# Windowed aggregation block: per-row gather prefetch on GpSimd, with index preparation separated from the other per-half preparation on the vector engine

A Trainium2 kernel in raw Bass, reviewed for correctness before it was run.

## The reference

~~~python
import numpy as np
import jax
import jax.numpy as jnp
def _softmax(x, axis=-1):
    return jax.nn.softmax(x, axis=axis)
def _gelu(x):
    return jax.nn.gelu(x, approximate=True)
def _silu(x):
    return jax.nn.silu(x)
def _sigmoid(x):
    return jax.nn.sigmoid(x)
def _layernorm(x, axis=-1, eps=1e-05):
    m = jnp.mean(x, axis=axis, keepdims=True)
    v = jnp.var(x, axis=axis, keepdims=True)
    return (x - m) / jnp.sqrt(v + eps)
def _scatter_add(tgt, idx, src, axis=0):
    return tgt.at[idx].add(src)
def _segment_sum(src, seg, n):
    return jax.ops.segment_sum(src, seg, n)
kernel_name = 'mk_gps_d1_gnn_r8_841c73'
def setup_inputs(seed: int=0):
    np.random.seed(seed)
    _w = jnp.asarray
    def _rec_inputs():
        import jax
        import jax.numpy as jnp
        _gk = jax.random.key(seed)
        x = -0.0006008 + 1.001 * jax.random.normal(jax.random.fold_in(_gk, 1), (6250, 256), jnp.float32)
        src = jax.random.randint(jax.random.fold_in(_gk, 2), (100000,), 0, 6250, jnp.int32)
        dst = jax.random.randint(jax.random.fold_in(_gk, 3), (100000,), 0, 6250, jnp.int32)
        _o = jnp.argsort(dst, stable=True)
        src = src[_o]
        dst = dst[_o]
        return (x, src, dst)
    x, src, dst = _rec_inputs()
    def _L0_gnn_setup():
        import jax, jax.numpy as jnp
        import numpy as np
        N_NODES = 1250
        N_EDGES = 40000
        D_IN = 256
        D_OUT = 256
        NEG_SLOPE = 0.2
        key = jax.random.key(seed)
        ks = jax.random.split(key, 8)
        feature = jax.random.normal(ks[0], (N_NODES, D_IN), dtype=jnp.float32)
        src = jax.random.randint(ks[1], (N_EDGES,), 0, N_NODES, dtype=jnp.int32)
        dst = jax.random.randint(ks[2], (N_EDGES,), 0, N_NODES, dtype=jnp.int32)
        s = 1.0 / np.sqrt(D_IN)
        W_s = jax.random.normal(ks[3], (D_OUT, D_IN), dtype=jnp.float32) * s
        W_t = jax.random.normal(ks[4], (D_OUT, D_IN), dtype=jnp.float32) * s
        W_attn = jax.random.normal(ks[5], (1, D_OUT), dtype=jnp.float32) * (1.0 / np.sqrt(D_OUT))
        W_fc = jax.random.normal(ks[6], (D_OUT, D_IN), dtype=jnp.float32) * s
        b_fc = jnp.zeros((D_OUT,), dtype=jnp.float32)
        return {'feature': feature, 'src': src, 'dst': dst, 'W_s': W_s, 'W_t': W_t, 'W_attn': W_attn, 'W_fc': W_fc, 'b_fc': b_fc}
    _L0_gnn_all = _L0_gnn_setup()
    _L0_gnn_in = {k: v for k, v in _L0_gnn_all.items() if k in ('W_s', 'W_t', 'W_attn', 'W_fc', 'b_fc')}
    del _L0_gnn_all
    def _L0_mix_setup():
        import jax, jax.numpy as jnp
        import numpy as np
        HEADS, DIM_HEAD = (8, 64)
        EPS = 1e-05
        def instance_norm(t):
            mu = jnp.mean(t, axis=-1, keepdims=True)
            var = jnp.mean((t - mu) ** 2, axis=-1, keepdims=True)
            return (t - mu) * jax.lax.rsqrt(var + EPS)
        key = jax.random.key(seed)
        k1, k2, k3, k4 = jax.random.split(key, 4)
        B, N, D = (8, 1024, 256)
        inner = HEADS * DIM_HEAD
        x = jax.random.normal(k1, (B, N, D), jnp.float32)
        w_qkv = jax.random.normal(k2, (3 * inner, D), jnp.float32) / np.sqrt(D).astype(np.float32)
        w_out = jax.random.normal(k3, (D, inner), jnp.float32) / np.sqrt(inner).astype(np.float32)
        b_out = 0.01 * jax.random.normal(k4, (D,), jnp.float32)
        return {'x': x, 'w_qkv': w_qkv, 'w_out': w_out, 'b_out': b_out}
    _L0_mix_all = _L0_mix_setup()
    _L0_mix_in = {k: v for k, v in _L0_mix_all.items() if k in ('w_qkv', 'w_out', 'b_out')}
    del _L0_mix_all
    def _L0_ffn_setup():
        import math
        import jax, jax.numpy as jnp
        import numpy as np
        CAPACITY_FACTOR = 1.25
        key = jax.random.key(seed)
        ks = jax.random.split(key, 5)
        B, L, D, F, E = (8, 1024, 256, 1024, 8)
        h = jax.random.normal(ks[0], (B, L, D), dtype=jnp.float32)
        gate_w = jax.random.normal(ks[1], (D, E), dtype=jnp.float32) * 0.02
        gate_b = jnp.zeros((E,), dtype=jnp.float32)
        w1 = jax.random.normal(ks[2], (E, D, F), dtype=jnp.float32) * (1.0 / math.sqrt(D))
        b1 = jnp.zeros((E, F), dtype=jnp.float32)
        w2 = jax.random.normal(ks[3], (E, F, D), dtype=jnp.float32) * (1.0 / math.sqrt(F))
        b2 = jnp.zeros((E, D), dtype=jnp.float32)
        return {'h': h, 'gate_w': gate_w, 'gate_b': gate_b, 'w1': w1, 'b1': b1, 'w2': w2, 'b2': b2}
    _L0_ffn_all = _L0_ffn_setup()
    _L0_ffn_in = {k: v for k, v in _L0_ffn_all.items() if k in ('gate_w', 'gate_b', 'w1', 'b1', 'w2', 'b2')}
    del _L0_ffn_all
    return {'x': x, 'src': src, 'dst': dst, 'L0_gnn_W_s': _L0_gnn_in['W_s'], 'L0_gnn_W_t': _L0_gnn_in['W_t'], 'L0_gnn_W_attn': _L0_gnn_in['W_attn'], 'L0_gnn_W_fc': _L0_gnn_in['W_fc'], 'L0_gnn_b_fc': _L0_gnn_in['b_fc'], 'L0_mix_w_qkv': _L0_mix_in['w_qkv'], 'L0_mix_w_out': _L0_mix_in['w_out'], 'L0_mix_b_out': _L0_mix_in['b_out'], 'L0_ffn_gate_w': _L0_ffn_in['gate_w'], 'L0_ffn_gate_b': _L0_ffn_in['gate_b'], 'L0_ffn_w1': _L0_ffn_in['w1'], 'L0_ffn_b1': _L0_ffn_in['b1'], 'L0_ffn_w2': _L0_ffn_in['w2'], 'L0_ffn_b2': _L0_ffn_in['b2']}
def reference(x, src, dst, L0_gnn_W_s, L0_gnn_W_t, L0_gnn_W_attn, L0_gnn_W_fc, L0_gnn_b_fc, L0_mix_w_qkv, L0_mix_w_out, L0_mix_b_out, L0_ffn_gate_w, L0_ffn_gate_b, L0_ffn_w1, L0_ffn_b1, L0_ffn_w2, L0_ffn_b2):
    import jax
    import jax.numpy as jnp
    def _L0_gnn_ref(feature, src, dst, W_s, W_t, W_attn, W_fc, b_fc):
        import jax, jax.numpy as jnp
        import numpy as np
        N_NODES = 1250
        N_EDGES = 40000
        D_IN = 256
        D_OUT = 256
        NEG_SLOPE = 0.2
        n = feature.shape[0]
        proj_s = feature @ W_s.T
        proj_t = feature @ W_t.T
        z = proj_s[src] + proj_t[dst]
        z = jnp.where(z >= 0, z, NEG_SLOPE * z)
        e = (z @ W_attn.T)[:, 0]
        m = jax.ops.segment_max(e, src, num_segments=n)
        m = jnp.where(jnp.isfinite(m), m, 0.0)
        e_exp = jnp.exp(e - m[src])
        denom = jax.ops.segment_sum(e_exp, src, num_segments=n)
        alpha = e_exp / denom[src]
        msg = feature[src] * alpha[:, None]
        agg = jax.ops.segment_sum(msg, dst, num_segments=n)
        return agg @ W_fc.T + b_fc
    def _L0_mix_ref(x, w_qkv, w_out, b_out):
        import jax, jax.numpy as jnp
        import numpy as np
        HEADS, DIM_HEAD = (8, 64)
        EPS = 1e-05
        def instance_norm(t):
            mu = jnp.mean(t, axis=-1, keepdims=True)
            var = jnp.mean((t - mu) ** 2, axis=-1, keepdims=True)
            return (t - mu) * jax.lax.rsqrt(var + EPS)
        B, N, _ = x.shape
        H, Dh = (HEADS, DIM_HEAD)
        qkv = jnp.einsum('bnd,ed->bne', x, w_qkv)
        q, k, v = jnp.split(qkv, 3, axis=-1)
        def to_heads(t):
            return t.reshape(B, N, H, Dh).transpose(0, 2, 1, 3)
        q, k, v = (to_heads(q), to_heads(k), to_heads(v))
        k = instance_norm(k)
        v = instance_norm(v)
        dots = jnp.einsum('bhnd,bhne->bhde', k, v)
        out = jnp.einsum('bhnd,bhde->bhne', q, dots) / N
        out = out.transpose(0, 2, 1, 3).reshape(B, N, H * Dh)
        return jnp.einsum('bne,de->bnd', out, w_out) + b_out
    def _L0_ffn_ref(h, gate_w, gate_b, w1, b1, w2, b2):
        import math
        import jax, jax.numpy as jnp
        import numpy as np
        CAPACITY_FACTOR = 1.25
        B, L, D = h.shape
        E = gate_w.shape[1]
        T = B * L
        C = max(1, math.ceil(CAPACITY_FACTOR * T / E))
        x = h.reshape(T, D)
        logits = x @ gate_w + gate_b
        probs = jax.nn.softmax(logits, axis=-1)
        idx = jnp.argmax(probs, axis=-1)
        prb = jnp.take_along_axis(probs, idx[:, None], axis=1)[:, 0]
        one_hot = jax.nn.one_hot(idx, E, dtype=jnp.float32)
        pos = (jnp.cumsum(one_hot, axis=0) * one_hot).sum(-1).astype(jnp.int32) - 1
        kept = pos < C
        pos_safe = jnp.where(kept, pos, C)
        buf = jnp.zeros((E, C, D), dtype=h.dtype).at[idx, pos_safe].set(x, mode='drop')
        hmid = jax.nn.relu(jnp.einsum('ecd,edf->ecf', buf, w1) + b1[:, None, :])
        ybuf = jnp.einsum('ecf,efd->ecd', hmid, w2) + b2[:, None, :]
        pos_g = jnp.minimum(pos, C - 1)
        y_tok = ybuf[idx, pos_g] * (prb * kept)[:, None]
        y = y_tok.reshape(B, L, D)
        y = jnp.nan_to_num(y, nan=0.0, posinf=10000.0, neginf=-10000.0)
        return y
    xn = _layernorm(x, axis=-1)
    x = x + _L0_gnn_ref(xn, src, dst, L0_gnn_W_s, L0_gnn_W_t, L0_gnn_W_attn, L0_gnn_W_fc, L0_gnn_b_fc) + _L0_mix_ref(xn[None], L0_mix_w_qkv, L0_mix_w_out, L0_mix_b_out)[0]
    x = x + _L0_ffn_ref(_layernorm(x, axis=-1)[None], L0_ffn_gate_w, L0_ffn_gate_b, L0_ffn_w1, L0_ffn_b1, L0_ffn_w2, L0_ffn_b2)[0]
    return x
_drawn_inputs = setup_inputs
def setup_inputs(seed=0):
    import zlib
    import numpy as np
    out = dict(_drawn_inputs(seed))
    spreads = {'L0_gnn_b_fc': (0.0, 0.1),
     'L0_ffn_gate_b': (0.0, 0.1),
     'L0_ffn_b1': (0.0, 0.723),
     'L0_ffn_b2': (0.0, 0.51)}
    factors = {'L0_mix_b_out': 4.961}
    for name, (base, spread) in spreads.items():
        noise = np.random.default_rng([zlib.crc32(name.encode()), seed]).standard_normal(out[name].shape)
        drawn = base * np.exp(spread * noise) if base else spread * noise
        out[name] = jnp.asarray(drawn.astype(out[name].dtype))
    for name, factor in factors.items():
        out[name] = (out[name] * factor).astype(out[name].dtype)
    return out
~~~

## The kernel before

This version passed the check below.

Parts that the change does not touch are left out, as marked.

~~~python
import concourse.bass as bass
from concourse import mybir
from contextlib import ExitStack
F32 = mybir.dt.float32
I32 = mybir.dt.int32
ALU = mybir.AluOpType
ACT = mybir.ActivationFunctionType
AX = mybir.AxisListType
P = 128
FLOAT_MAX = 3.4028234663852886e38
BIG = 1.0e30
LN_EPS = 1e-5
SLOPE = 0.2
class Steps:
    def __init__(self, eng, sem):
        self.eng, self.sem, self.base, self.n = eng, sem, 0, 0
    def enter(self, i, first, per_pass):
        self.start, self.per_pass = self.base + self.n, per_pass
        self.base, self.n = self.start + (i - first) * per_pass, 0
    def leave(self, passes):
        assert self.n == self.per_pass, (self.n, self.per_pass)
        self.base, self.n = self.start + passes * self.per_pass, 0
# ... lines 23 to 25 left out
    def wait(self, but=0):
        self.eng.wait_ge(self.sem, self.base + self.n - but)
    def hold(self, past):
        hold(self.eng, self.sem, self.base + self.n, past)
    def then(self, ins):
# ... lines 31 to 38 left out
RSQRT_STEPS = 10
def wait(eng, sem, value):
    if not isinstance(value, int) or value > 0:
        eng.wait_ge(sem, value)
def hold(eng, sem, value, held):
    if not isinstance(value, int) or value > 0:
        eng.wait_ge(sem, value)
        eng.sem_inc(held, 1)
def at(v, t):
    if isinstance(t, int):
        return v[:, t, :]
    return v[:, bass.ds(t, 1), :].rearrange("p a c -> p (a c)")
def span(t, n):
    return slice(t, t + n) if isinstance(t, int) else bass.ds(t, n)
def graph_transformer_kernel(nc, x, src, dst, W_s, W_t, W_attn, W_fc, b_fc, w_qkv, w_out, b_out,
                             gate_w, gate_b, w1, b1, w2, b2, out):
    N, D = x.shape
    E = src.shape[0]
    NT = (N + P - 1) // P
    NP = NT * P
    TAIL = N - (NT - 1) * P
    PAD_NODE = NP - 1
    HALF = 8
    PASS = 2 * HALF
    PASSES = (E + P * PASS - 1) // (P * PASS)
    ET = PASSES * PASS
    HALVES = 2 * PASSES
    EC = ET + PASS
    FULL_B = E // (P * P)
    FULL_T = E // P - FULL_B * P
    REST = E % P
    ZW = D + 2
    HEADS, DH = 8, 64
    INNER = HEADS * DH
    PAIRS = INNER // P
    NE, _, F = w1.shape
    FT = F // P
    CAP = max(1, -(-5 * N // (4 * NE)))
    CT = (CAP + P - 1) // P
    SLOTS = CT * P
    DC = D // P
    TABW = 3 * NT
    ROWW = D + 2
    ACCS = 4
    ACC_ROWS = NP + P
    assert DC == 2 and NT == PASSES
    proj_s = nc.dram_tensor("proj_s", (NP, ZW), F32, kind="Internal").ap()
    proj_t = nc.dram_tensor("proj_t", (NP, ZW), F32, kind="Internal").ap()
    node_rows = nc.dram_tensor("node_rows", (NP, ROWW), F32, kind="Internal").ap()
    edge_rows = nc.dram_tensor("edge_rows", (2, ET * P), F32, kind="Internal").ap()
    acc = [nc.dram_tensor(f"acc{a}", (ACC_ROWS, D), F32, kind="Internal").ap() for a in range(ACCS)]
    moe_in = nc.dram_tensor("moe_in", (NE * SLOTS + NP, D), F32, kind="Internal").ap()
    moe_out = nc.dram_tensor("moe_out", (NE * SLOTS, D), F32, kind="Internal").ap()
    with ExitStack() as ctx:
        def sb(name, shape, dt=F32):
            return ctx.enter_context(nc.sbuf_tensor(name, shape, dt))
        def sem(name):
            return ctx.enter_context(nc.semaphore(name))
        s_held = sem("held")
        psum = ctx.enter_context(nc.psum_tensor("psum", [P, 8, 512], F32))
# ... lines 99 to 184 left out
        LOADS = 12
# ... lines 186 to 189 left out
        FIRST = len(jobs)
# ... lines 191 to 196 left out
        GROUPS = len(jobs) // 4
        dve = Steps(nc.vector, s_dve)
        with nc.Block() as block:
# ... lines 200 to 252 left out
            def _(v):
# ... lines 254 to 329 left out
                dve.then(v.tensor_tensor(misfit[0:HALVES, :], extremes[0:HALVES, 1:2], extremes[0:HALVES, 0:1], ALU.subtract))
                v.tensor_scalar(misfit[0:HALVES, :], misfit[0:HALVES, :], P - 0.5, None, ALU.is_gt).then_inc(s_ends, 1)
                v.tensor_scalar(diagonal[0:HALVES, :], ident[0:HALVES, 0:HALVES], extremes[0:HALVES, 0:1], None, ALU.mult).then_inc(s_ends, 1)
                v.wait_ge(s_base, 1)
                dve.done(v.memset(win_rows[:, HALVES:], 0))
# ... lines 335 to 351 left out
            def _(pe):
# ... lines 353 to 405 left out
                for c in range(DC):
                    pe.matmul(psum[:, 3, HALVES + 1 + c:HALVES + 2 + c], attn[0:1, c * P:(c + 1) * P], ones[0:1, 0:1], start=True, stop=True)
                pe.matmul(psum[:, 3, HALVES:HALVES + 1], ones[0:HALVES, :], misfit[0:HALVES, :], start=True, stop=True).then_inc(s_base, 1)
            @block.scalar
            def _(act):
# ... lines 411 to 494 left out
        Z_BANK = (0, 1, 2, 7)
        APART = 2.0 ** 100
# ... lines 497 to 503 left out
        with nc.Block() as block:
            @block.gpsimd
            def _(g):
# ... lines 507 to 521 left out
                with g.Else():
                    def half(i, h):
                        k = 2 * i + h
                        hold(g, s_idx, k + 1, s_held)
                        LAG = HALF // 2
                        def first(u):
                            g.indirect_dma_start(z[:, HALF * h + u, :], None, proj_s, bass.IndirectOffsetOnAxis(
                                ap=idx[h][:, 0, u:u + 1], axis=0)).then_inc(s_zin1[u % LAG], 16)
                        def second(u):
                            hold(g, s_zin1[u % LAG], 16 * (2 * k + u // LAG + 1), s_held)
                            g.indirect_dma_start(z[:, HALF * h + u, :], None, proj_t, bass.IndirectOffsetOnAxis(
                                ap=idx[h][:, 1, u:u + 1], axis=0), compute_op=ALU.add).then_inc(s_zin[HALF * h + u], 16)
                        for u in range(LAG):
                            first(u)
# ... lines 536 to 544 left out
            def _(act):
                with act.If(windowed(act) > 0):
                    def fetch_sources(k):
                        hold(act, s_pen, HALF * k, s_held)
                        act.dma_start(src_row, edge_rows[0, span(k * HALF * P, HALF * P)].partition_broadcast(P)).then_inc(s_srcr, 16)
                    def penalties(i, h):
                        k = 2 * i + h
# ... lines 552 to 598 left out
                with act.Else():
                    def leaky(i, h, u):
                        T = PASS * i + HALF * h + u
# ... lines 602 to 633 left out
            def _(pe):
# ... lines 635 to 677 left out
                with pe.Else():
                    for b in range(4):
                        pe.matmul(psum[:, 4 + b, 0:2 * TABW], zeros[:, 0:P], zeros[:, 0:2 * TABW], start=True, stop=True).then_inc(s_tab, 1)
                    def half(i, h):
                        k = 2 * i + h
                        for u in range(HALF):
                            T = HALF * k + u
# ... lines 685 to 707 left out
            def _(v):
                with v.If(windowed(v) > 0):
                    dve = Steps(v, s_path2)
                    def indices(k, h):
                        dve.done(v.tensor_copy(w_win[h], win_rows[:, span(k, 1)]))
                        v.tensor_copy(w_idx[h], edges[:, 0, span(HALF * k, HALF)]).then_inc(s_idx, 1)
                    def sources(k, h):
                        v.tensor_scalar(neg_src[h], attr[:, 0, span(HALF * k, HALF)], -APART, None, ALU.mult).then_inc(s_neg, 1)
                    def hot(k):
                        wait(v, s_dstr, 16 * k + 16)
                        v.tensor_scalar(hot_T, dst_row, win_base[:, span(k, 1)], row_id[:, :], ALU.subtract, ALU.is_equal).then_inc(s_hotT, 1)
                    def table(c):
                        return psum[:, 5:7, 0:8 * NT].rearrange("p b (t c) -> p b t c", c=2 * NT)[:, :, :, c * NT:(c + 1) * NT]
# ... lines 721 to 753 left out
                    PER_MERGE = 7
                    def step(i, h, first=False, last=False, ending=False):
                        k = 2 * i + h
                        def next_score(u):
                            if not last:
                                weighted_sum(k + 1, 1 - h, u)
                        if not last:
                            hot(k + 1)
                        wait(v, s_tab, 2 * k - 2)
                        lo = attr[:, 2, span(HALF * k, HALF)].unsqueeze(2).to_broadcast([P, HALF, P])
                        hi = attr[:, 1, span(HALF * k, HALF)].unsqueeze(2).to_broadcast([P, HALF, NT])
                        dve.done(v.tensor_tensor(lo_w[h], lo, count[:, :].unsqueeze(1).to_broadcast([P, HALF, P]), ALU.is_equal))
                        wait(v, s_vexp, HALF * k)
# ... lines 767 to 769 left out
                        for u in range(HALF):
                            if u % 4 == 0:
                                hold(v, s_row, 2 * k + u // 4 + 1, s_held)
                            v.tensor_tensor_reduce(ttr_w[:, u, :], psum[:, 3 + u // 4, (u % 4) * P:(u % 4 + 1) * P], pen_w[:, u, :], 1.0, -3.0e38,
                                                   ALU.subtract, ALU.max, top_w[:, u:u + 1]).then_inc(s_top, 1)
                        dve.done(v.tensor_copy(score_all[:, span(HALF * k, HALF)], score_w[h]))
                        wait(v, s_top, HALF * k + HALF)
                        v.tensor_tensor(expo_w, score_w[h], top_w, ALU.subtract).then_inc(s_dif, 1)
                        dve.done(v.tensor_tensor(top_share, top_w, inv_count, ALU.mult))
                        if not ending:
                            wait(v, s_in[1 - h], 16 * (HALF + 1) * (i + 1 + h))
                            indices(k + 3, 1 - h)
                            sources(k + 2, h)
                        dve.wait()
# ... lines 784 to 787 left out
                        else:
                            merge(k - 1, next_score)
                        if not last:
                            wait(v, s_sc, HALF * k + 2 * HALF)
                        dve.wait()
                        wait(v, s_hot, k + 1)
                    PER_STEP = 3 + 1 + 1 + 1 + PER_MERGE
                    dve.then(v.tensor_scalar(attn_w, attn[:, :], 1.0 - SLOPE, None, ALU.mult))
                    indices(0, 0)
                    indices(1, 1)
                    sources(0, 0)
                    sources(1, 1)
                    hot(0)
                    wait(v, s_in[0], 16 * (HALF + 1))
                    indices(2, 0)
                    for u in range(HALF):
                        weighted_sum(0, 0, u)
# ... lines 805 to 813 left out
                    step(PASSES - 1, 1, last=True, ending=True)
                    merge(HALVES - 1, lambda u: None)
                    dve.wait()
                with v.Else():
                    dve = Steps(v, s_path2)
                    def prepare(i, h):
                        c = span(PASS * i + HALF * h, HALF)
                        dve.done(v.tensor_copy(at3[h], attr[:, :, c]))
                        v.tensor_copy(idx[h], edges[:, :, c]).then_inc(s_idx, 1)
                    def merge(k):
                        wait(v, s_ev, 4 * k + 4)
# ... lines 825 to 843 left out
                    MERGE = 12
                    def half(i, h):
                        k = 2 * i + h
                        for u in range(HALF):
                            T = HALF * k + u
# ... lines 849 to 858 left out
                        for u in range(HALF):
                            T = HALF * k + u
# ... lines 861 to 863 left out
                            dve.done(v.tensor_scalar(pen[:, u % 2, :], row[:, 0:P], at3[h][:, 0, u:u + 1], -BIG, ALU.not_equal, ALU.mult))
                            dve.hold(s_held)
                            v.tensor_tensor_reduce(ttr_out[:, u % 2, 0:P], row[:, P:2 * P], pen[:, u % 2, :], 1.0, -3.0e38, ALU.add, ALU.max,
                                                   top[:, u:u + 1]).then_inc(s_top, 1)
# ... lines 868 to 870 left out
                        dve.done(v.tensor_tensor(hi_hot[h][:, :, 0:NT], hot, top.unsqueeze(2).to_broadcast([P, HALF, NT]), ALU.mult))
                        dve.then(v.tensor_copy(score_all[:, span(HALF * k, HALF)], score[h]))
                        wait(v, s_exp, k + 1)
                        v.tensor_tensor(hi_hot[h][:, :, 2 * NT:3 * NT], hot, expo.unsqueeze(2).to_broadcast([P, HALF, NT]),
# ... lines 875 to 877 left out
                    PER = 2 * (MERGE + 2 + HALF + 2 + 1)
# ... lines 879 to 895 left out
            def _(sp):
# ... lines 897 to 899 left out
                with sp.If(windowed(sp) > 0):
                    def fetch(k):
                        sp.dma_start(dst_row, edge_rows[1, span(k * HALF * P, HALF * P)].partition_broadcast(P)).then_inc(s_dstr, 16)
                    fetch(0)
                    clear(acc[0][NT * P:ACC_ROWS, :])
                    clear(acc[1][(NT - 1) * P:ACC_ROWS, :])
                    clear(moe_in[NT * P:NE * SLOTS, :])
                    with sp.Fori(0, NT) as k:
                        hold(sp, s_hotT, k + 1, s_held)
                        fetch(k + 1)
                        clear(acc[0][span(k * P, P), :])
                        clear(moe_in[span(k * P, P), :])
                    with sp.Fori(0, HALVES - 1 - NT) as k:
                        hold(sp, s_hotT, k + NT + 1, s_held)
                        fetch(k + NT + 1)
                        clear(acc[1][span(k * P, P), :])
                    sp.wait_ge(s_zero, 16 * (3 + 2 * NT + HALVES - 1 - NT))
                with sp.Else():
                    for a in range(ACCS):
# ... lines 919 to 921 left out
        m = Arena()
        idx = [m.take(HALF).bitcast(I32) for _ in range(2)]
        dst_h = [m.take(HALF) for _ in range(2)]
        score_h = [m.take(HALF) for _ in range(2)]
        out_idx = [m.take(HALF).bitcast(I32) for _ in range(2)]
        rows = m.take(PASS, ROWW)
        msg = m.take(HALF, D)
        weight = m.take(2, 1)
# ... lines 930 to 932 left out
        earlier = m.take(HALF)
        away = m.take(HALF)
        x_tile = m.take(D)
        squares = m.take(2, INNER)
        k_sb = m.take(INNER)
        v_sb = m.take(INNER)
        var = m.take(2, HEADS)
        norm_kv = m.take(HEADS)
        inv_kv = m.take(HEADS)
        scratch = m.take(HEADS)
        trash = m.take(1)
        to_window = [m.take(1).bitcast(I32) for _ in range(2)]
        rel = [m.take(HALF) for _ in range(2)]
        wide_diff = m.take(HALF)
        wide_alpha = m.take(HALF)
        wide_picked = m.take(HALF, P)
        window = m.take(2, D)
        s_idx, s_mr = sem("row_indices_ready"), sem("max_rsum_stored")
        s_rows = [sem(f"rows_in{i}") for i in range(PASS)]
        s_acc = [sem(f"accumulated{a}") for a in range(ACCS)]
        s_dr, s_oi, s_w3, s_pick, s_m, s_msg = sem("dst_rows_broadcast"), sem("out_indices_ready"), sem("weights_done"), sem("picks_done"), sem("messages_ready"), sem("messages_copied")
        s_xt3, s_kv, s_sq, s_kc, s_nv, s_dots = sem("mix_x_ready"), sem("kv_ready"), sem("squares_done"), sem("keys_copied"), sem("values_ready"), sem("dots_added")
        s_red = sem("squares_summed")
        s_half, s_wacc = s_rows[0:2], s_acc[0:2]
        s_to, s_diff, s_wexp, s_win = sem("to_window_ready"), sem("differences_ready"), sem("window_weights_done"), sem("window_sums_done")
        s_xz, s_xr = sem("x_padding_zero"), sem("x_loaded_again")
        s_path3 = sem("path_steps3")
        with nc.Block() as block:
            @block.sync
            def _(sp):
                sp.dma_start(node_rows.rearrange("(t p) c -> p t c", p=P)[:, :, D:ROWW], max_rsum[:, :, :]).then_inc(s_mr, 16)
                sp.wait_ge(s_xz, 1)
                sp.dma_start(x_all[:, 0:NT - 1, :], x[0:(NT - 1) * P, :].rearrange("(t p) c -> p t c", p=P)).then_inc(s_xr, 16)
                sp.dma_start(x_all[0:TAIL, NT - 1, :], x[(NT - 1) * P:N, :]).then_inc(s_xr, 16)
                sp.wait_ge(s_xr, 32)
            @block.gpsimd
            def _(g):
                g.wait_ge(s_mr, 16)
                with g.If(windowed(g) > 0):
                    def fetch_half(k, h):
                        hold(g, s_idx, k + 1, s_held)
                        for u in range(HALF):
                            g.indirect_dma_start(rows[:, HALF * h + u, :], None, node_rows,
                                                 bass.IndirectOffsetOnAxis(ap=idx[h][:, u:u + 1], axis=0)).then_inc(s_half[h], 16)
                    def add_window(i, h):
                        k = 2 * i + h
                        hold(g, s_to, k + 1, s_held)
                        hold(g, s_msg, k + 1, s_held)
                        hold(g, s_wacc[h], 16 * i, s_held)
                        g.indirect_dma_start(acc[h], bass.IndirectOffsetOnAxis(ap=to_window[h], axis=0), window[:, h, :],
                                             None, compute_op=ALU.add).then_inc(s_wacc[h], 16)
                    def step(i):
                        fetch_half(2 * i + 1, 1)
                        add_window(i, 0)
                        fetch_half(2 * i + 2, 0)
                        add_window(i, 1)
                    fetch_half(0, 0)
                    step(0)
                    with g.Fori(1, PASSES) as i:
                        step(i)
                    for h in range(2):
                        g.wait_ge(s_wacc[h], 16 * PASSES)
                    g.wait_ge(s_half[0], 16 * HALF * (PASSES + 1))
                with g.Else():
                    def gather(k, h):
                        hold(g, s_idx, k + 1, s_held)
                        return lambda u: g.indirect_dma_start(
                            rows[:, HALF * h + u, :], None, node_rows,
                            bass.IndirectOffsetOnAxis(ap=idx[h][:, u:u + 1], axis=0)).then_inc(s_rows[HALF * h + u], 16)
                    def scatter(k, h, u):
                        a = u % ACCS
                        n = (HALF // ACCS) * k + u // ACCS
                        hold(g, s_msg, HALF * k + u + 1, s_held)
                        hold(g, s_acc[a], 16 * n, s_held)
                        g.indirect_dma_start(acc[a], bass.IndirectOffsetOnAxis(ap=out_idx[h][:, u:u + 1], axis=0), msg[:, u, :],
                                             None, compute_op=ALU.add).then_inc(s_acc[a], 16)
                    def half(i, h):
                        k = 2 * i + h
                        fetch = gather(k + 1, 1 - h)
                        hold(g, s_oi, k + 1, s_held)
                        for u in range(HALF):
                            fetch(u)
                            scatter(k, h, u)
                    fetch = gather(0, 0)
                    for u in range(HALF):
                        fetch(u)
                    half(0, 0)
                    half(0, 1)
                    with g.Fori(1, PASSES) as i:
                        half(i, 0)
                        half(i, 1)
                    for a in range(ACCS):
                        g.wait_ge(s_acc[a], 16 * (ET // ACCS))
                    for u in range(HALF):
                        g.wait_ge(s_rows[u], 16 * (PASSES + 1))
            @block.scalar
            def _(act):
                def mix(i):
                    wait(act, s_kv, i)
                    act.copy(x_tile, at(xn_all, i)).then_inc(s_xt3, 1)
                    wait(act, s_kv, i + 1)
                    wait(act, s_red, i)
# ... lines 1035 to 1038 left out
                with act.If(windowed(act) > 0):
                    def step(i, h):
                        k = 2 * i + h
                        wait(act, s_diff, k + 1)
                        act.activation(wide_diff, wide_diff, ACT.Exp).then_inc(s_wexp, 1)
                        wait(act, s_win, HALF * k + HALF)
                        wait(act, s_wacc[h], 16 * i)
                        act.copy(window[:, h, :], psum[:, h, 0:D]).then_inc(s_msg, 1)
                    step(0, 0)
# ... lines 1048 to 1053 left out
                with act.Else():
                    def half(i, h):
                        k = 2 * i + h
                        for u in range(HALF):
                            T = HALF * k + u
                            wait(act, s_rows[HALF * h + u], 16 * (i + 1))
                            wait(act, s_pick, T - 1)
                            act.activation(weight[:, u % 2, :], rows[:, HALF * h + u, D:D + 1], ACT.Exp, scale=-1.0,
                                           bias=score_h[h][:, u:u + 1]).then_inc(s_w3, 1)
# ... lines 1063 to 1065 left out
                    def give(i, h, u):
                        k = 2 * i + h
                        T = HALF * k + u
# ... lines 1069 to 1079 left out
            def _(pe):
# ... lines 1081 to 1097 left out
                with pe.If(windowed(pe) > 0):
                    def window_sums(i, h):
                        k = 2 * i + h
                        wait(pe, s_msg, k - 1)
                        for u in range(HALF):
                            wait(pe, s_pick, HALF * k + u + 1)
                            pe.matmul(psum[:, h, 0:D], wide_picked[:, u, :], rows[:, HALF * h + u, 0:D],
                                      start=(u == 0), stop=(u == HALF - 1)).then_inc(s_win, 1)
                    def step(i, first=False):
                        window_sums(i, 0)
                        if not first:
                            add_dots(i - 1)
                        keys_values(i)
# ... lines 1111 to 1115 left out
                with pe.Else():
                    def spread(i, h):
                        k = 2 * i + h
                        wait(pe, s_idx, k + 1)
                        wait(pe, s_pick, HALF * k)
                        for u in range(HALF):
                            mm = pe.matmul(psum[:, u // 4, (u % 4) * P:(u % 4 + 1) * P], dst_h[h][:, u:u + 1].to_broadcast([P, P]), ident[:, :],
                                           start=True, stop=True)
                        mm.then_inc(s_dr, 1)
                    def sums(i, h):
                        k = 2 * i + h
                        for u in range(HALF):
                            T = HALF * k + u
                            wait(pe, s_pick, T + 1)
                            wait(pe, s_msg, T - 1)
                            pe.matmul(psum[:, 2 + u % 2, 0:D], picked[:, u % 2, :], rows[:, HALF * h + u, 0:D],
                                      start=True, stop=True).then_inc(s_m, 1)
                    def whole(i):
                        spread(i, 0)
                        sums(i, 0)
                        keys_values(i)
                        spread(i, 1)
                        sums(i, 1)
                        add_dots(i)
                    whole(0)
                    with pe.Fori(1, PASSES) as i:
                        whole(i)
            @block.vector
            def _(v):
                v.memset(x_all[96:P, NT - 1, :], 0.0).then_inc(s_xz, 1)
                def mix(i, dve):
                    wait(v, s_sq, 2 * i + 2)
                    dve.done(v.tensor_reduce(var[:, 0, :], squares[:, 0, :].rearrange("p (h d) -> p h d", d=DH), AX.X, ALU.add))
                    ins = v.tensor_reduce(var[:, 1, :], squares[:, 1, :].rearrange("p (h d) -> p h d", d=DH), AX.X, ALU.add)
                    ins.then_inc(s_red, 1)
                    wait(v, s_red, i + 1)
                    dve.wait()
                    dve.then(v.tensor_scalar(var, var, 1.0 / DH, LN_EPS, ALU.mult, ALU.add))
                    dve.then(v.tensor_tensor(norm_kv, var[:, 0, :], var[:, 1, :], ALU.mult))
                    rsqrt(v, dve, inv_kv, norm_kv, scratch)
                    wait(v, s_dots, i)
                    v.tensor_tensor(v_sb.rearrange("p (h d) -> p h d", d=DH), psum[:, 5, :].rearrange("p (h d) -> p h d", d=DH),
                                    inv_kv.unsqueeze(2).to_broadcast([P, HEADS, DH]), ALU.mult).then_inc(s_nv, 1)
                PER_MIX = 3 + RSQRT_STEPS
                with v.If(windowed(v) > 0):
                    dve = Steps(v, s_path3)
                    def prepare(i, h):
                        c = span(PASS * i + HALF * h, HALF)
                        dve.done(v.tensor_scalar(rel[h], dst_f[:, c], win_base[:, span(2 * i + h, 1)], None, ALU.subtract))
                        dve.done(v.tensor_copy(score_h[h], score_all[:, c]))
                        v.tensor_copy(idx[h], edges[:, 0, c]).then_inc(s_idx, 1)
                    def step(i, h):
                        k = 2 * i + h
                        wait(v, s_wacc[h], 16 * i)
                        v.tensor_copy(to_window[h], win_nodes[:, span(k, 1)]).then_inc(s_to, 1)
                        wait(v, s_half[h], 16 * HALF * (i + 1))
                        row = rows[:, HALF * h:HALF * h + HALF, :]
                        v.tensor_tensor(wide_diff, score_h[h], row[:, :, D], ALU.subtract).then_inc(s_diff, 1)
                        wait(v, s_wexp, k + 1)
                        dve.then(v.tensor_tensor(wide_alpha, wide_diff, row[:, :, D + 1], ALU.mult))
                        wait(v, s_win, HALF * k)
                        for u in range(HALF):
                            v.tensor_scalar(wide_picked[:, u, :], count[:, :], rel[h][:, u:u + 1], wide_alpha[:, u:u + 1],
                                            ALU.is_equal, ALU.mult).then_inc(s_pick, 1)
                        wait(v, s_win, HALF * k + HALF)
                        prepare(i + 1, h)
                    PER_STEP = 1 + 2
                    prepare(0, 0)
                    prepare(0, 1)
                    step(0, 0)
                    step(0, 1)
                    mix(0, dve)
                    with v.Fori(1, PASSES) as i:
                        dve.enter(i, 1, 2 * PER_STEP + PER_MIX)
                        step(i, 0)
                        step(i, 1)
                        mix(i, dve)
                    dve.leave(PASSES - 1)
                with v.Else():
                    dve = Steps(v, s_path3)
                    def prepare(i, h):
                        c = span(PASS * i + HALF * h, HALF)
                        dve.done(v.tensor_copy(dst_h[h], dst_f[:, c]))
                        dve.done(v.tensor_copy(score_h[h], score_all[:, c]))
                        v.tensor_copy(idx[h], edges[:, 0, c]).then_inc(s_idx, 1)
                    def half(i, h):
                        k = 2 * i + h
                        wait(v, s_dr, k + 1)
                        row = [psum[:, u // 4, (u % 4) * P:(u % 4 + 1) * P] for u in range(HALF)]
                        for u in range(HALF):
                            dve.wait(1)
                            dve.done(v.scalar_tensor_tensor(out=skip_out[:, u % 2, :], in0=row[u], scalar=dst_h[h][:, u:u + 1], in1=below[:, :],
                                                                  op0=ALU.is_equal, op1=ALU.mult, accum_out=earlier[:, u:u + 1]))
                        dve.wait()
                        dve.then(v.tensor_scalar(away, dst_h[h], trash, -1.0, ALU.subtract, ALU.mult))
                        dve.then(v.scalar_tensor_tensor(out=away, in0=earlier, scalar=1.0, in1=away, op0=ALU.min, op1=ALU.mult))
                        wait(v, s_acc[ACCS - 1], 16 * (HALF // ACCS) * (k - 1))
                        v.tensor_tensor(out_idx[h], away, dst_h[h], ALU.add).then_inc(s_oi, 1)
                        for u in range(HALF):
                            T = HALF * k + u
                            wait(v, s_w3, T + 1)
                            dve.then(v.tensor_tensor(alpha[:, u % 2, :], weight[:, u % 2, :], rows[:, HALF * h + u, D + 1:D + 2], ALU.mult))
                            wait(v, s_m, T - 1)
                            v.tensor_scalar(picked[:, u % 2, :], row[u], dst_h[h][:, u:u + 1], alpha[:, u % 2, :], ALU.is_equal,
                                            ALU.mult).then_inc(s_pick, 1)
                        wait(v, s_m, HALF * k + HALF)
                        wait(v, s_pick, HALF * k + HALF)
                        prepare(i + 1, h)
                    PER_HALF = HALF + 2 + HALF + 2
                    dve.then(v.tensor_scalar(trash, row_id[:, :], float(NP), None, ALU.add))
# ... lines 1226 to 1261 left out
        with nc.Block() as block:
            @block.sync
            def _(sp):
                def loads(n):
                    def load(t, slot):
                        wait(sp, s_sum, t - 1)
                        for a in range(n):
                            sp.dma_start(parts[:, slot, a, :], acc[a][span(t * P, P), :]).then_inc(s_pin[slot], 16)
                    load(0, 0)
                    load(1, 1)
# ... lines 1272 to 1390 left out
            def _(v):
# ... lines 1392 to 1406 left out
                def residual(t, slot):
# ... lines 1408 to 1411 left out
                    v.tensor_tensor(xt, xt, summed[:, slot, 0, :], ALU.add).then_inc(s_xa, 1)
                    hold(v, s_xa, t + 1, s_held)
                    dve.done(v.bn_stats(stats, xt))
                    dve.hold(s_held)
                    dve.then(v.bn_aggr(pair[:, slot, :], stats))
                    dve.done(v.tensor_copy(at(mean_var, t), pair[:, slot, :]))
# ... lines 1418 to 1522 left out
        HG = 2 * FT
        IG = DC * CT // 4
        with nc.Block() as block:
            @block.sync
            def _(sp):
                sp.dma_start(b2_all, b2.partition_broadcast(P)).then_inc(s_b2, 16)
                def load(e, s):
                    wait(sp, s_y, CT * (e - 1))
                    ei = span(e, 1)
                    sp.dma_start(w1_sb[:, s, :, :], w1[ei, :, :].rearrange("a (c p) f -> p (a c) f", p=P)).then_inc(s_win[s], 16)
                    sp.dma_start(w2_sb[:, s, :].rearrange("p (f d) -> p f d", d=D), w2[ei, :, :].rearrange("a (f p) d -> p (a f) d", p=P)).then_inc(s_win[s], 16)
                    sp.dma_start(rows_in[:, s, :].rearrange("p (t c) -> p t c", c=D),
                                 moe_in[span(e * SLOTS, SLOTS), :].rearrange("(t p) c -> p t c", p=P)).then_inc(s_win[s], 16)
                def store(e, s):
                    for j in range(CT):
                        wait(sp, s_yc, CT * e + j + 1)
                        sp.dma_start(moe_out[span(e * SLOTS + j * P, P), :], y_sb[:, j % 2, :]).then_inc(s_ys[j % 2], 16)
                load(0, 0)
                load(1, 1)
# ... lines 1542 to 1551 left out
            def _(pe):
                def expert_(e, s):
                    wait(pe, s_win[s], 48 * ((e - s) // 2 + 1) if isinstance(e, int) else 24 * (e - s) + 48)
                    for q in range(IG):
                        wait(pe, s_itc, IG * e + q - 1)
# ... lines 1557 to 1561 left out
                    for f in range(FT):
                        for n in range(2):
                            G = HG * e + 2 * f + n
# ... lines 1565 to 1583 left out
            def _(act):
                def expert_(e):
# ... lines 1586 to 1590 left out
                    for f in range(FT):
                        for n in range(2):
                            G = HG * e + 2 * f + n
# ... lines 1594 to 1596 left out
                            act.activation(hid[:, f, n * 512:(n + 1) * 512], psum[:, bank, :], ACT.Relu,
                                           bias=b1T[:, span(e * FT + f, 1)]).then_inc(s_hc, 1)
                expert_(0)
                with act.Fori(1, NE) as i:
# ... lines 1601 to 1612 left out
        RING = 7
# ... lines 1614 to 1622 left out
        with nc.Block() as block:
# ... lines 1624 to 1630 left out
            def _(v):
                def tile(i, u):
# ... lines 1633 to 1635 left out
                    yu = y[:, u, :]
                    v.tensor_scalar(yu, got[:, u, :], gate_prob[:, span(t, 1)], None, ALU.mult).then_inc(s_rd, 1)
                    wait(v, s_rd, t + 1)
                    dve.done(v.tensor_scalar(high, yu, FLOAT_MAX, None, ALU.is_gt))
# ... lines 1640 to 1654 left out
            def _(sp):
                def store(t, u):
                    wait(sp, s_o, t + 1)
                    sp.dma_start(out[span(t * P, P), :], y[:, u, :]).then_inc(s_os[u], 16)
                with sp.Fori(0, NT // RING - 1) as i:
                    for u in range(RING):
# ... lines 1661 to 1667 left out
_INS = ['x', 'src', 'dst', 'L0_gnn_W_s', 'L0_gnn_W_t', 'L0_gnn_W_attn', 'L0_gnn_W_fc', 'L0_gnn_b_fc', 'L0_mix_w_qkv',
        'L0_mix_w_out', 'L0_mix_b_out', 'L0_ffn_gate_w', 'L0_ffn_gate_b', 'L0_ffn_w1', 'L0_ffn_b1', 'L0_ffn_w2',
        'L0_ffn_b2']
def kernel(**inputs):
# ... lines 1672 to 1677 left out
    for name in _INS:
        a = _np.ascontiguousarray(inputs[name])
        arrays[f"in_{name}_dram"] = a
        args.append(nc.dram_tensor(f"in_{name}_dram", a.shape, _mybir.dt.from_np(a.dtype), kind="ExternalInput").ap())
    args.append(nc.dram_tensor("out_0_dram", tuple(inputs['x'].shape), _mybir.dt.float32, kind="ExternalOutput").ap())
# ... lines 1683 to 1686 left out
~~~

## The change

The edit starts node-row gathers for the next half of edges earlier. Each gather waits until the matmul that consumed its own row slot has finished, and the accumulating window write of half k-2 goes out in the middle of fetch k. On the vector engine the gather indices are refilled as soon as the previous gathers have landed. The relative positions and scores are refilled once the picks are built, without waiting for the window matmuls.

~~~diff
--- before.py
+++ after.py
@@ -971,26 +971,26 @@
                 with g.If(windowed(g) > 0):
                     def fetch_half(k, h):
                         hold(g, s_idx, k + 1, s_held)
                         for u in range(HALF):
+                            hold(g, s_win, HALF * (k - 2) + u + 1, s_held)
                             g.indirect_dma_start(rows[:, HALF * h + u, :], None, node_rows,
                                                  bass.IndirectOffsetOnAxis(ap=idx[h][:, u:u + 1], axis=0)).then_inc(s_half[h], 16)
-                    def add_window(i, h):
-                        k = 2 * i + h
+                            if u == HALF // 2 - 1 and not (isinstance(k, int) and k < 2):
+                                add_window(k - 2, h)
+                    def add_window(k, h):
                         hold(g, s_to, k + 1, s_held)
                         hold(g, s_msg, k + 1, s_held)
-                        hold(g, s_wacc[h], 16 * i, s_held)
+                        hold(g, s_wacc[h], 8 * (k - h), s_held)
                         g.indirect_dma_start(acc[h], bass.IndirectOffsetOnAxis(ap=to_window[h], axis=0), window[:, h, :],
                                              None, compute_op=ALU.add).then_inc(s_wacc[h], 16)
-                    def step(i):
+                    fetch_half(0, 0)
+                    fetch_half(1, 1)
+                    fetch_half(2, 0)
+                    with g.Fori(1, PASSES) as i:
                         fetch_half(2 * i + 1, 1)
-                        add_window(i, 0)
                         fetch_half(2 * i + 2, 0)
-                        add_window(i, 1)
-                    fetch_half(0, 0)
-                    step(0)
-                    with g.Fori(1, PASSES) as i:
-                        step(i)
+                    add_window(HALVES - 1, 1)
                     for h in range(2):
                         g.wait_ge(s_wacc[h], 16 * PASSES)
                     g.wait_ge(s_half[0], 16 * HALF * (PASSES + 1))
                 with g.Else():
@@ -1162,25 +1162,29 @@
                     def prepare(i, h):
                         c = span(PASS * i + HALF * h, HALF)
                         dve.done(v.tensor_scalar(rel[h], dst_f[:, c], win_base[:, span(2 * i + h, 1)], None, ALU.subtract))
                         dve.done(v.tensor_copy(score_h[h], score_all[:, c]))
-                        v.tensor_copy(idx[h], edges[:, 0, c]).then_inc(s_idx, 1)
+                    def indices(i, h):
+                        v.tensor_copy(idx[h], edges[:, 0, span(PASS * i + HALF * h, HALF)]).then_inc(s_idx, 1)
                     def step(i, h):
                         k = 2 * i + h
                         wait(v, s_wacc[h], 16 * i)
                         v.tensor_copy(to_window[h], win_nodes[:, span(k, 1)]).then_inc(s_to, 1)
                         wait(v, s_half[h], 16 * HALF * (i + 1))
+                        indices(i + 1, h)
                         row = rows[:, HALF * h:HALF * h + HALF, :]
                         v.tensor_tensor(wide_diff, score_h[h], row[:, :, D], ALU.subtract).then_inc(s_diff, 1)
                         wait(v, s_wexp, k + 1)
                         dve.then(v.tensor_tensor(wide_alpha, wide_diff, row[:, :, D + 1], ALU.mult))
                         wait(v, s_win, HALF * k)
                         for u in range(HALF):
                             v.tensor_scalar(wide_picked[:, u, :], count[:, :], rel[h][:, u:u + 1], wide_alpha[:, u:u + 1],
                                             ALU.is_equal, ALU.mult).then_inc(s_pick, 1)
-                        wait(v, s_win, HALF * k + HALF)
+                        wait(v, s_pick, HALF * k + HALF)
                         prepare(i + 1, h)
                     PER_STEP = 1 + 2
+                    indices(0, 0)
+                    indices(0, 1)
                     prepare(0, 0)
                     prepare(0, 1)
                     step(0, 0)
                     step(0, 1)
~~~

## The check

The check is the build for the chip, then a run in the instruction-level simulator with its race detector on. The run must end, and the outputs must be finite and agree with the reference within bounds. The ways it can end:

A. it passes
B. a data race: two accesses to the same memory (SBUF, PSUM or DRAM) that nothing orders, a PSUM bank conflict among them
C. a semaphore race: a wait that different increments can meet, or an increment or clear that is not ordered with a wait and can change what the wait sees
D. deadlock or hang: instructions wait on each other for ever, whether the build finds the cycle, the simulator stops, or the run times out
E. NaN or inf turns up in an output or on the way
F. wrong values: finite, but they differ from the reference by more than the check allows
G. a read of memory that was never written or still holds another tile's data, or an access out of bounds
H. the build refuses the kernel: no space, an operand or instruction that the hardware rules do not allow, or a check of the builder such as low-precision accumulation
I. the chip stops the program with an error

## The review, before the run

Sizes are NT = PASSES = 49 and HALVES = 98. Because `dst` is sorted, a 1024-edge half spans about 64 nodes, so the windowed branch should run.

**Gather slots (`rows`).** The new `hold(g, s_win, HALF * (k - 2) + u + 1, s_held)` orders gather (k, u) after matmul u of half k-2. The vector reads of columns D and D+1 precede the picks that feed that matmul. For k = 0 and 1 the value is at most 0 and is skipped. Safe.

**Index buffers.** `indices(i + 1, h)` follows `wait(v, s_half[h], 16 * HALF * (i + 1))`, so all eight gathers reading `idx[h]` have finished. The next fetch needs the resulting `s_idx`, so later increments of `s_half[h]` cannot satisfy the earlier wait. Step k raises `s_idx` to k+3, which is what fetch k+2 needs.

**Window writes.** Fetches 2 to 98 issue windows 0 to 96, and the tail issues 97. That is 49 per parity, matching `16 * PASSES`. The value `8 * (k - h)` equals 16·i. At loop trip i = 1 it gives a wait for 0, which is met at once. `s_half[0]` receives 50 halves, matching `PASSES + 1`.

**Deadlock.** Fetch k needs `s_idx`, `s_win`, `s_to` and `s_msg` from half k-2, and `s_wacc` from window k-4. Half k-2 needs fetch k-2 and window k-4. No cycle.

**Loosened end of step.** `wait(v, s_pick, HALF * k + HALF)` covers the last readers of `rel[h]`, `score_h[h]` and `wide_alpha`. `wide_picked` is still protected by `wait(v, s_win, HALF * k)`. The PSUM banks keep their `s_msg` waits. The `dve` count stays 1 + 2 per step.

**Score buffers, steady state.** `prepare(i+1, h)` only signals through `dve.done`. A later `dve.then` on `wide_alpha`, or the waits in `mix`, runs before step (i+1, h) reads `score_h[h]`. Safe.

**Score buffers, first step: least trust.** Previously `prepare(0, 0)` wrote `rel[0]`, then `score_h[0]`, then `idx[0]` with `s_idx`. The gather waited for `s_idx`, and the vector engine waited for that gather through `s_half[0]`. That chain also proved that the `score_h[0]` copy had completed, because it preceded the index copy on an in-order engine.

Now `indices(0, 0)` and `indices(0, 1)` come before both prepares. `s_idx` = 1 and the whole `s_half[0]` = 128 chain can complete without saying anything about `score_h[0]`. The sequence is:

- `prepare(0, 0)` writes `score_h[0]`, bringing `s_path3` to 2.
- `prepare(0, 1)` brings it to 4.
- `step(0, 0)` copies `to_window[0]`, waits for `s_half[0]` and copies `idx[0]`.
- `v.tensor_tensor(wide_diff, score_h[h], row[:, :, D], ALU.subtract)` reads `score_h[0]`.

No wait on `s_path3` lies between. The first is inside `dve.then` on `wide_alpha`, after this read. It protects `rel[0]` and, for the next step, `score_h[1]`, but comes too late for `score_h[0]`.

The Trainium skill's VectorE page ("VectorE: DVE Perf Modes") says the pipeline drain does not make a same-engine read-after-write safe, and lists a semaphore or one intervening operation as remedies. Several operations intervene here, so real values would probably be right.

The detector asks for an ordering, though. The rest of the kernel behaves as if same-engine hazards at a distance count: `dve.wait(1)` guards alternating `skip_out`, `ttr_w` has a separate scratch slice per u, and `dve.then` follows dependent operations. A `dve.wait()` after the two initial prepares would close the gap.

**Numerics, shapes, space.** Values, index ranges and buffers are unchanged. Padding of `EC = ET + PASS` still covers the extra half. Register expressions resemble those already used in this engine's loops.

The main doubt is whether the detector accepts vector program order across the intervening operations.

A 20%, B 73%, C 2%, D 2%, E 0.5%, F 1%, G 0.5%, H 1%, I 0%.

Forecast: B.

## The result

The version failed with a data race.

~~~text
RaceCondition: Single-core race (core 0)
READ(pool_mem) without proper synchronization with prior op WRITE(pool_mem) which is DVE instruction #5077, but this READ is only synchronized with DVE instructions through #5074.
Prior Instruction I-5338 : DVE TensorCopy out=[dt.float32@pool_mem_set+32:[[13800, 128], [1, 8]]] in=[dt.float32@score_all_set:[[800, 128], [1, 8]]]  update:S[path_steps3]++1
Current Instruction I-5344 : DVE TensorTensor out=[dt.float32@pool_mem_set+9135:[[13800, 128], [1, 8]]] in=[dt.float32@pool_mem_set+32:[[13800, 128], [1, 8]], dt.float32@pool_mem_set+320:[[13800, 128], [258, 8]]] op=AluOpType.subtract  update:S[differences_ready]++1
~~~

## The repair

A later version passed the same check. Against the failing version:

~~~diff
--- before.py
+++ after.py
@@ -1165,18 +1165,19 @@
                         dve.done(v.tensor_copy(score_h[h], score_all[:, c]))
                     def indices(i, h):
                         v.tensor_copy(idx[h], edges[:, 0, span(PASS * i + HALF * h, HALF)]).then_inc(s_idx, 1)
                     def step(i, h):
                         k = 2 * i + h
                         wait(v, s_wacc[h], 16 * i)
                         v.tensor_copy(to_window[h], win_nodes[:, span(k, 1)]).then_inc(s_to, 1)
                         wait(v, s_half[h], 16 * HALF * (i + 1))
                         indices(i + 1, h)
+                        dve.wait()
                         row = rows[:, HALF * h:HALF * h + HALF, :]
                         v.tensor_tensor(wide_diff, score_h[h], row[:, :, D], ALU.subtract).then_inc(s_diff, 1)
                         wait(v, s_wexp, k + 1)
                         dve.then(v.tensor_tensor(wide_alpha, wide_diff, row[:, :, D + 1], ALU.mult))
                         wait(v, s_win, HALF * k)
                         for u in range(HALF):
                             v.tensor_scalar(wide_picked[:, u, :], count[:, :], rel[h][:, u:u + 1], wide_alpha[:, u:u + 1],
                                             ALU.is_equal, ALU.mult).then_inc(s_pick, 1)
                         wait(v, s_pick, HALF * k + HALF)
~~~

## Why

**The fault.** The failing version moved the index copies of the first two halves ahead of the preparation that fills the scores:

`indices(0, 0)`, `indices(0, 1)`, `prepare(0, 0)`, `prepare(0, 1)`, `step(0, 0)`.

Before the change, `prepare(0, 0)` wrote `rel[0]`, then `score_h[0]`, then `idx[0]` with `.then_inc(s_idx, 1)`. The gather waits for `s_idx`, and the vector engine waits for the gather with `wait(v, s_half[h], 16 * HALF * (i + 1))`. Passing that wait therefore also showed that the vector instructions up to the index copy were finished, and the score copy was among them.

After the change, `s_idx` reaches 1 through `indices(0, 0)`, which stands before the score copy. The same wait on `s_half[0]` for 128 now proves completion only as far as that index copy.

**The message, counted out.** In the arena, two `idx` and two `dst_h` buffers of 8 elements fill offsets 0 to 31, so `+32` is `score_h[0]`. Two more `score_h` and two `out_idx` buffers bring `rows` to 64, and column `D` = 256 of its first row is `+320`. The writer copies from the start of `score_all` and updates `path_steps3`, so it is `dve.done(v.tensor_copy(score_h[h], score_all[:, c]))` in `prepare(0, 0)`. The reader is the `wide_diff` subtraction with h = 0.

The vector instructions run `indices(0, 0)`, `indices(0, 1)`, `rel[0]`, `score_h[0]`. If the last is #5077, the first is #5074, which is exactly the instruction through which the tool says the read is synchronized. The six instruction numbers after I-5338, up to I-5344, also fit the end of `prepare(0, 1)` and `step(0, 0)`: `rel[1]`, `score_h[1]`, `to_window[0]`, the `s_half` wait, the index copy, then the read. The counting assumes that the wait takes one instruction number.

**Later steps.** The code shows an order for them. `step(0, 1)` runs after `wait(v, s_wexp, k + 1)` of `step(0, 0)`. That wait depends on `s_diff` from a vector instruction later than the copy into `score_h[1]`. The refill of `score_h[0]` for the next pass is covered in the same way by `step(0, 1)`. The refill of `score_h[1]` is followed by the waits in `mix`.

**The repair.** Its one added line, `dve.wait()` before the subtraction, waits on `s_path3`. At `step(0, 0)` the two prepares have signalled four times and the wait is for `base + n` = 4; the score copy's own increment is the second. This is a real wait on the writer's completion, so it cures the missing order. `Steps.wait` as printed does not change `n`, so `PER_STEP = 1 + 2` still holds.

**What has no part in it.** The GpSimd edits (the `s_win` hold per gather, the moved `add_window`) and the looser wait on `s_pick` remain in the version that passed.

**Not settled.** A single `dve.wait()` after the two opening prepares should also do, since by this reading only the first step lacked an order; not run. The bodies of `done` and `then` are left out above, so their counting is inferred from `PER_STEP`.

## On a chip

Probably only the checker objects. The Trainium skill's VectorE page measured stale same-engine reads when the two operations are consecutive, and found that one intervening Vector operation removes the effect. Here four Vector operations and a wait on the gathers lie between the write and the read; no chip run is shown.

## The review in hindsight

The review named the buffer, the writer, the reader and the trip, and chose the right letter. The deciding step was asking what the old wait had proved besides its stated purpose: "That chain also proved that the `score_h[0]` copy had completed, because it preceded the index copy on an in-order engine." It then saw that moving the index copies forward lets "`s_idx` = 1 and the whole `s_half[0]` = 128 chain" finish with no word about the scores. The tool's "only synchronized with DVE instructions through #5074" is that same statement in numbers.

It also separated the first step, which is the trip in the report, from the steady state. Its judgement that values would probably be right despite the race agrees with the skill page. Its proposed fix, a `dve.wait()` after the opening prepares, stands outside `step` where the repair that ran stands inside; the review's version is not run. No real flaw shows.

## What to carry to other kernels

When a signalling Vector instruction is moved earlier, list every Vector instruction that stood in front of it: a wait on its semaphore, even through another engine and a DMA, may have been the only order for those too. Look at the opening trips apart from the loop, since later trips may have other waits in between. In raw code, the race detector did not take program order on the Vector engine as ordering a write and a later read, even with other Vector operations between them; put a wait on the writer's own semaphore before the read.
